# A change to a kernel

A Trainium2 kernel in raw Bass. Each change is traced through the code before it is run; then its result is given, and at the end why.

## The inputs

From the reference program:

~~~python
kernel_name = 'mk_xattn_ffn_d2_seqx_r8_5e05f7'
~~~

The reference program's inputs, by name, type and shape:

~~~text
x: float32 [128, 64, 128]
ctx_1024: float32 [128, 64, 128]
mask_BxS2_bf0: bool [128, 64]
L0_xattn_Wq: float32 [128, 128]
L0_xattn_bq: float32 [128]
L0_xattn_Wk: float32 [128, 128]
L0_xattn_bk: float32 [128]
L0_xattn_Wv: float32 [128, 128]
L0_xattn_bv: float32 [128]
L0_xattn_Wo: float32 [128, 128]
L0_xattn_bo: float32 [128]
L0_ffn_norm_scale: float32 [128]
L0_ffn_gate_w: float32 [32, 128]
L0_ffn_gate_b: float32 [32]
L0_ffn_w1: float32 [32, 256, 128]
L0_ffn_b1: float32 [32, 256]
L0_ffn_w2: float32 [32, 128, 128]
L0_ffn_b2: float32 [32, 128]
L1_xattn_Wq: float32 [128, 128]
L1_xattn_bq: float32 [128]
L1_xattn_Wk: float32 [128, 128]
L1_xattn_bk: float32 [128]
L1_xattn_Wv: float32 [128, 128]
L1_xattn_bv: float32 [128]
L1_xattn_Wo: float32 [128, 128]
L1_xattn_bo: float32 [128]
L1_ffn_gate_w: float32 [8, 128]
L1_ffn_w1: float32 [8, 352, 128]
L1_ffn_w3: float32 [8, 352, 128]
L1_ffn_w2: float32 [8, 128, 352]
~~~

## The kernel

This version passes the check below. Parts that the changes do not touch are left out, as marked.

~~~python
from contextlib import ExitStack
from functools import partial
import concourse.bass as bass
from concourse import mybir
F32 = mybir.dt.float32
BF16 = mybir.dt.bfloat16
I32 = mybir.dt.int32
U32 = mybir.dt.uint32
U8 = mybir.dt.uint8
ALU = mybir.AluOpType
ACT = mybir.ActivationFunctionType
AX = mybir.AxisListType
P = 128
B, S, D = 128, 64, 128
HEADS = 16
HD = D // HEADS
TOKENS = B * S
TILES = TOKENS // P
ITERS = TILES // 2
UNITS = 4
SCALE = float(HD) ** -0.5
EPS = 1e-5
MASKED = -1e30
E0, K0, F0 = 32, 4, 128
E1, K1, F1 = 8, 2, 352
F1_BLOCKS = [128, 128, 96]
# ... lines 27 to 33 stand in the diff
        self.n = m * 2 + c
        self.half = m + c // 2
        self.par = c % 2
        self.g = self.n + base
    def at(self, k):
        return Step(self.m, self.c + k, self.base)
    def first(self, k):
        return isinstance(self.g, int) and self.g < k
# ... lines 42 to 44 left out
def build(nc, a, out, xs, ys, bias_parts):
    with ExitStack() as ctx:
# ... lines 47 to 50 left out
        bank = [ctx.enter_context(nc.psum_tensor(f"bank{i}", [P, 512], F32)) for i in range(8)]
# ... lines 52 to 59 left out
        ident = sb("ident", [P, P])
        head_of = sb("head_of", [P, 4])
        before = sb("before", [P, P], BF16)
        ones_b = sb("ones_b", [P, P], BF16)
        seq_of = sb("seq_of", [2, P], BF16)
        mask_rows = sb("mask_rows", [2, TILES, S], BF16)
        cos = sb("cos", [P, S])
        sin = sb("sin", [P, S])
# ... lines 68 to 76 left out
        arena = sb("arena", [P, ARENA])
        place = [0]
        def carve(width, dt=F32):
            lo = place[0]
            place[0] += width if dt in (F32, I32, U32) else (width + 1) // 2
            assert place[0] <= ARENA, place[0]
            v = arena[:, lo:place[0]]
            return v if dt == F32 else v.bitcast(dt)
        def carve2(width, dt=F32):
            return [carve(width, dt) for _ in range(2)]
# ... lines 87 to 96 left out
        mask_u8 = arena[0:2, 256:256 + TILES * S // 4].bitcast(U8)
        with nc.Block() as block:
            @block.sync
            def _(sp):
                row = lambda x: x.rearrange("(a n) -> a n", a=1).broadcast_to([P, D])
                col = lambda x: x.rearrange("(n a) -> n a", a=1)
                loads = [(ident[:], a["ident"]), (head_of[:], a["head_of"]), (wide_t, a["before"]),
# ... lines 104 to 106 left out
                         (gate_b[:], a["L0_ffn_gate_b"].rearrange("(a n) -> a n", a=1).broadcast_to([P, E0])),
# ... lines 108 to 120 left out
            @block.vector
            def _(dve):
                nc.vector.memset(zeros[:], 0.0)
                nc.vector.memset(ones_b[:], 1.0)
                nc.vector.memset(ones_f[:], 1.0)
                nc.vector.memset(power[:], -0.5)
                dve.wait_ge(const_in, 16 * N_CONST)
                nc.vector.tensor_copy(before[:], wide_t)
                nc.vector.tensor_copy(seq_of[:], arena[0:2, 4096:4096 + P])
                nc.vector.tensor_scalar(mask_rows[:].rearrange("b i s -> b (i s)"), mask_u8, MASKED, None,
                                        ALU.mult).then_inc(setup_dve, 1)
                dve.wait_ge(setup_dve, 1)
            @block.gpsimd
            def _(pool):
                for q in range(2):
                    nc.gpsimd.memset(Vbd[q][:], 0.0).then_inc(setup_pool, 1)
                pool.wait_ge(setup_pool, 2)
                for q in range(2):
                    nc.gpsimd.memset(Vbd[q][0:64, :, :, 0, HD:HD + 1], 1.0)
                    nc.gpsimd.memset(Vbd[q][64:128, :, :, 1, HD:HD + 1], 1.0).then_inc(setup_pool, 1)
                pool.wait_ge(setup_pool, 4)
# ... lines 142 to 148 left out
        filled = sem("filled")
        gathered = [sem(f"gathered{q}") for q in range(2)]
        names = ("stats_a", "moments_a", "eps_a", "rstd_a", "normed", "cx_psum", "cx", "v_psum", "vbd", "qk_psum",
# ... lines 152 to 165 stand in the diff
            Sc = carve2(512)
            Pt = carve2(512)
            AO = carve2(2 * HEADS * (HD + 1))
            rec = carve2(2 * HEADS)
            aon = carve2(2 * D)
            aoT = carve2(2 * D)
            xb = carve2(2 * D)
            z = None if layer else carve2(2 * D)
            t = carve2(2 * D)
            tT = carve2(2 * D)
            lg, tp, ta = carve2(2 * (E1 if layer else E0)), carve2(16), carve2(16, U32)
            small = {n: carve2(w) for n, w in (("st_a", 12), ("mv_a", 4), ("ve_a", 2), ("rs_a", 2), ("st_r", 12),
                                               ("mv_r", 4), ("ve_r", 2), ("rs_r", 2), ("ms", 2), ("ms1", 2),
                                               ("ms2", 2), ("r2", 2))}
            gb = carve2(2 * K0 * D) if layer else None
            gi = carve2(2 * K0, I32) if layer else None
            wq, wk, wv, wo = (Wm[:, 4 * layer + n, :] for n in range(4))
            bq, bk = bias_t[:, 2 * layer:2 * layer + 1], bias_t[:, 2 * layer + 1:2 * layer + 2]
            bv, bo = bias_r[:, 3 * layer, :], bias_r[:, 3 * layer + 1, :]
            n_e = E1 if layer else E0
            gw = gate_w[:, E0:E0 + E1] if layer else gate_w[:, 0:E0]
            S_, T_, O_, M_, P_ = bank[0:2], bank[2:4], bank[4:6], bank[6], bank[7]
            base = layer * ITERS
            def tiles(buf, i):
                return buf[:, bass.ds(i.n * 2, 2), :]
# ... lines 191 to 204 stand in the diff
                    def load(i):
                        q = i.par
                        if not i.first(2):
# ... lines 208 to 212 left out
                    load(Step(0, 0, base))
                    load(Step(0, 1, base))
# ... lines 215 to 217 left out
                    with sp.Fori(1, ITERS // 2) as m:
                        for c in range(2):
                            i = Step(m, c, base)
# ... lines 221 to 224 left out
                    if not layer:
                        sp.wait_ge(filled, 16 * ITERS)
                    if layer:
                        sp.dma_start(W1a, a["w13_1"]).then_inc(expert_in, 16)
                        sp.dma_start(W1b[:, :, :], a["w2_1"]).then_inc(expert_in, 16)
                @block.gpsimd
                def _(pool):
# ... lines 232 to 238 stand in the diff
                            if not (isinstance(nx.n, int) and nx.n < 2):
                                pool.wait_ge(s["combined"], nx.n - 1)
                            nc.gpsimd.tensor_copy(gi[q].rearrange("p (i k) -> p i k", i=2),
                                                  tiles(slot, nx)).then_inc(s["index_copied"], 1)
                            hold(pool, s["index_copied"], nx.n + 1)
# ... lines 244 to 248 left out
                        if prep:
# ... lines 250 to 252 left out
                            nc.gpsimd.tensor_scalar(ve, small["mv_a"][q].rearrange("p (i c) -> p i c", i=2)[:, :, 1],
                                                    EPS, None, ALU.add).then_inc(s["eps_a"], 1)
                            pool.wait_ge(s["eps_a"], nx.g + 1)
                            nc.gpsimd.tensor_tensor(rs, ve, power[:], ALU.pow).then_inc(s["rstd_a"], 1)
                        if post:
                            q = pv.par
                            if not pv.first(2):
                                hold(pool, s["added"], pv.g - 1)
# ... lines 261 to 275 stand in the diff
                            var = mv.rearrange("p (i c) -> p i c", i=2)[:, :, 1]
                            hold(pool, s["moments_r"], pv.g + 1)
                            nc.gpsimd.tensor_scalar(ve, var, EPS, None, ALU.add).then_inc(s["pool_r"], 1)
                            pool.wait_ge(s["pool_r"], pv.g + 1)
                            nc.gpsimd.tensor_tensor(rs, ve, power[:], ALU.pow).then_inc(s["rstd_r"], 1)
                            if not layer:
                                ms, ms1, ms2 = small["ms"][q], small["ms1"][q], small["ms2"][q]
                                pool.wait_ge(s["rstd_r"], pv.g + 1)
                                nc.gpsimd.tensor_tensor(ms, rs, rs, ALU.mult).then_inc(s["ms_r"], 1)
                                pool.wait_ge(s["ms_r"], pv.g * 4 + 1)
                                nc.gpsimd.tensor_tensor(ms1, ms, var, ALU.mult).then_inc(s["ms_r"], 1)
                                hold(pool, s["ms_r"], pv.g * 4 + 2)
# ... lines 288 to 293 stand in the diff
                                                        z[q].rearrange("p (i d) -> p i d", i=2), ALU.add)
# ... lines 295 to 301 stand in the diff
                                                  ).then_inc(s["top_kept"], 1)
                    bodies(pool, body)
                @block.vector
                def _(dve):
# ... lines 306 to 315 left out
                    def normalise(i, dst, mv, rs):
                        q = i.par
                        for j in range(2):
                            last = nc.vector.tensor_scalar(
                                dst[q][:, j * D:(j + 1) * D],
                                X[:, bass.ds(i.n * 2 + j, 1), :].rearrange("p i d -> p (i d)"),
                                mv[q][:, 2 * j:2 * j + 1], rs[q][:, j:j + 1], ALU.subtract, ALU.mult)
                        return last
                    def combine(i):
                        q = i.par
                        dve.wait_ge(gathered[q], (i.half + 1) * 16 * 2 * K0)
                        for k in range(K0):
                            for j in range(2):
                                xt = X[:, bass.ds(i.n * 2 + j, 1), :].rearrange("p i d -> p (i d)")
                                at = (j * K0 + k) * D
                                last = nc.vector.scalar_tensor_tensor(
                                    xt, gb[q][:, at:at + D], wts[:, bass.ds(i.n * 2 + j, 1), k], xt,
                                    ALU.mult, ALU.add)
# ... lines 334 to 336 left out
                        last.then_inc(s["combined"], 1)
                    def score_unit(i, r):
                        g4 = i.g * UNITS
                        dve.wait_ge(s["score_psum"], g4 + r + 1)
                        src = S_[r % 2][:, :].rearrange("p (h k) -> p h k", k=S)
                        m8 = mx[:, 8 * r:8 * r + 8]
                        nc.vector.tensor_reduce(m8, src, AX.X, ALU.max).then_inc(s["score_max"], 1)
                        dve.wait_ge(s["score_max"], g4 + r + 1)
# ... lines 345 to 352 stand in the diff
                            q = pp.par
                            dst = lg[q][:, 0:2 * n_e].rearrange("p (i e) -> p i e", i=2)
                            if layer:
                                nc.vector.tensor_copy(dst, src).then_inc(s["logits"], 1)
                            else:
                                nc.vector.tensor_tensor(dst, src, gate_b[:].unsqueeze(1).broadcast_to([P, 2, E0]),
                                                        ALU.add).then_inc(s["logits"], 1)
                            hold(dve, s["logits"], pp.g + 1)
                            for j in range(2):
                                nc.vector.max(tp[q][:, 8 * j:8 * j + 8], lg[q][:, j * n_e:(j + 1) * n_e]
                                              ).then_inc(s["top8"], 1)
                            hold(dve, s["top8"], pp.g * 2 + 2)
                            for j in range(2):
                                last_ = nc.vector.max_index(ta[q][:, 8 * j:8 * j + 8], tp[q][:, 8 * j:8 * j + 8],
                                                            lg[q][:, j * n_e:(j + 1) * n_e])
                            last_.then_inc(s["chosen"], 1)
                        if post:
# ... lines 370 to 372 left out
                            nc.vector.reciprocal(rec[q].unsqueeze(2), ao[:, :, HD:HD + 1]).then_inc(s["o_recip"], 1)
                            dve.wait_ge(s["o_recip"], pv.g + 1)
                            nc.vector.tensor_tensor(aon[q].rearrange("p (h c) -> p h c", c=HD), ao[:, :, 0:HD],
                                                    rec[q].unsqueeze(2).broadcast_to([P, 2 * HEADS, HD]),
                                                    ALU.mult).then_inc(s["o_normed"], 1)
                        if prep:
                            if layer:
                                combine(nx)
                                hold(dve, s["combined"], nx.n + 1)
# ... lines 382 to 384 left out
                        if units:
                            score_unit(i, 0)
                        if prep:
                            dve.wait_ge(s["rstd_a"], nx.g + 1)
                            normalise(nx, xn, small["mv_a"], small["rs_a"]).then_inc(s["normed"], 1)
                        if units:
                            score_unit(i, 1)
                            score_unit(i, 2)
                        if post:
# ... lines 394 to 396 left out
                            nc.vector.tensor_tensor(tiles(X, pv), P_[:, 0:2 * D].rearrange("p (i d) -> p i d", i=2),
                                                    xb[q].rearrange("p (i d) -> p i d", i=2),
                                                    ALU.add).then_inc(s["added"], 1)
                            hold(dve, s["added"], pv.g + 1)
                            stats(pv, small["st_r"], small["mv_r"], "stats_r", "moments_r")
                        if units:
                            score_unit(i, 3)
                        if prep:
                            q = nx.par
                            dve.wait_ge(s["v_psum"], nx.g + 1)
                            for u in range(2):
                                rows = slice(64 * u, 64 * u + 64)
                                src = M_[rows, :].rearrange("p (b h u d) -> p h b u d", b=4, u=2, d=HD)[:, :, :, u, :]
                                bvv = bv[rows, :].rearrange("p (h u d) -> p h u d", u=2, d=HD)[:, :, u, :]
                                last_ = nc.vector.tensor_tensor(
                                    Vbd[q][rows, :, :, u, 0:HD], src,
                                    bvv.unsqueeze(2).broadcast_to([64, 8, 4, HD]), ALU.add)
                            last_.then_inc(s["vbd"], 1)
                        if prep and layer:
                            q = nx.par
                            dve.wait_ge(s["rot"], nx.n + 1)
                            for buf, tab in ((QKe, cos), (QKr, sin)):
                                v = buf.rearrange("p (b s) -> p b s", s=S)
# ... lines 420 to 431 stand in the diff
                                normalise(pv, z, small["mv_r"], small["rs_r"]).then_inc(s["z"], 1)
                                dve.wait_ge(s["z"], pv.g + 1)
                                dve.wait_ge(s["ms_r"], pv.g * 4 + 4)
                                for j in range(2):
                                    last_ = nc.vector.scalar_tensor_tensor(
                                        t[q][:, j * D:(j + 1) * D], z[q][:, j * D:(j + 1) * D],
                                        small["r2"][q][:, j:j + 1], bias_r[:, 2, :], ALU.mult, ALU.mult)
                                last_.then_inc(s["t_ready"], 1)
                    bodies(dve, body)
                @block.scalar
                def _(act):
                    def project(dst, src_bank, b0, b1):
                        nc.scalar.activation(dst[:, 0:2 * D], src_bank[:, 0:2 * D], ACT.Identity, bias=b0)
                        return nc.scalar.activation(dst[:, 2 * D:4 * D], src_bank[:, 2 * D:4 * D], ACT.Identity,
                                                    bias=b1)
                    def exps(i, r):
# ... lines 448 to 455 stand in the diff
                        if units:
                            exps(i, 0)
                        if prep:
                            act.wait_ge(s["cx_psum"], nx.g + 1)
                            nc.scalar.activation(CX[nx.par], M_[:, :], ACT.Copy).then_inc(s["cx"], 1)
                        if units:
                            exps(i, 1)
                            exps(i, 2)
                        if prep:
                            act.wait_ge(s["qk_psum"], nx.g + 1)
                            if layer:
                                if not (isinstance(nx.n, int) and nx.n < 1):
                                    act.wait_ge(s["rope"], nx.n)
                                project(QKe, P_, bq, bk).then_inc(s["qk"], 1)
# ... lines 470 to 481 stand in the diff
                                for b in range(2):
                                    rows = slice(64 * b, 64 * b + 64)
                                    c = 2 * (HD + 1)
                                    src = O_[w][rows, 0:16 * c].rearrange("p (h b c) -> p h b c", h=8, b=2)[:, :, b, :]
                                    dst = AO[i.par][rows, w * 8 * c:(w + 1) * 8 * c].rearrange("p (h c) -> p h c", h=8)
                                    last_ = nc.scalar.activation(dst, src, ACT.Copy)
                            last_.then_inc(s["o_copied"], 1)
                    bodies(act, body)
                @block.tensor
                def _(pe):
                    def scores(i, r):
                        g4 = i.g * UNITS
                        if not (isinstance(g4, int) and g4 + r < 2):
                            (pe.wait_ge if layer else partial(hold, pe))(s["centred"], g4 + r - 1)
                        sbk = S_[r % 2]
                        if not layer:
                            nc.tensor.matmul(sbk[:, :].rearrange("p (w j k) -> p w j k", w=2, j=4), seq_of[:],
# ... lines 499 to 511 stand in the diff
                        pe.wait_ge(s["centred"], i.g * UNITS + r + 1)
                        for k in range(4):
                            last = nc.tensor.transpose(T_[r % 2][:, k * P:(k + 1) * P],
                                                       Sc[r % 2][:, k * P:(k + 1) * P], ident[:])
                        last.then_inc(s["t_psum"], 1)
                    def values(i, r):
                        if r == 0:
                            pe.wait_ge(s["vbd"], i.g + 1)
                            if not i.first(1):
                                pe.wait_ge(s["o_copied"], i.g)
                        pe.wait_ge(s["probs"], i.g * UNITS + r + 1)
                        c = 4 * (HD + 1)
                        for w in range(2):
                            for jj in range(2):
                                hp = 2 * r + jj
                                k = 2 * w + jj
                                last = nc.tensor.matmul(
                                    O_[w][:, c * hp:c * hp + c], Pt[r % 2][:, k * P:(k + 1) * P],
# ... lines 530 to 536 stand in the diff
                            scores(i, 0)
                            scores(i, 1)
# ... lines 539 to 546 stand in the diff
                            last_.then_inc(s["ot_psum"], 1)
                        if units:
                            turn(i, 0)
                            scores(i, 2)
                        if prep:
                            q = nx.par
                            pe.wait_ge(ctx_in[q], (nx.half + nx.base // 2 + 1) * 16)
# ... lines 554 to 561 stand in the diff
                                last_ = nc.tensor.transpose(M_[:, (2 + w) * P:(3 + w) * P],
                                                            xn[q][:, w * P:(w + 1) * P], ident[:])
                            last_.then_inc(s["cx_psum"], 1)
                        if units:
                            values(i, 0)
                            turn(i, 1)
# ... lines 568 to 574 stand in the diff
                            scores(i, 3)
                            values(i, 1)
                        if prep:
                            q = nx.par
                            pe.wait_ge(s["cx"], nx.g + 1)
                            for b in range(4):
                                for u in range(2):
                                    last_ = nc.tensor.matmul(M_[64 * u:64 * u + 64, b * P:(b + 1) * P],
                                                             CX[q][:, b * S:(b + 1) * S], wv, start=True, stop=True)
                            last_.then_inc(s["v_psum"], 1)
                        if units:
                            turn(i, 2)
                        if prep:
                            q = nx.par
                            if post:
                                pe.wait_ge(s["added"], pv.g + 1)
                            nc.tensor.matmul(P_[:, 0:2 * D], wq, CX[q][:, 2 * D:4 * D], start=True, stop=True)
                            nc.tensor.matmul(P_[:, 2 * D:4 * D], wk, CX[q][:, 0:2 * D], start=True, stop=True
                                             ).then_inc(s["qk_psum"], 1)
                        if units:
                            values(i, 2)
                        if prep and layer:
                            pe.wait_ge(s["qk"], nx.g + 1)
                            nc.tensor.matmul(P_[:, 0:2 * D], Wm[:, 8, :], CX[q][:, 2 * D:4 * D], start=True, stop=True)
                            nc.tensor.matmul(P_[:, 2 * D:4 * D], Wm[:, 9, :], CX[q][:, 0:2 * D], start=True, stop=True
# ... lines 600 to 624 stand in the diff
        chained = [0]
        hot = sem("hot")
        ranks = sem("ranks")
# ... lines 628 to 635 left out
        def slots(layer):
# ... lines 637 to 641 left out
            oh = [carve(TE, BF16) for _ in range(K)]
            CT, INC, POS = (carve(TE) for _ in range(3))
# ... lines 644 to 664 left out
            with nc.Block() as block:
                @block.gpsimd
                def _(pool):
                    nc.gpsimd.iota(iota_e, pattern=[[1, E]], base=0, channel_multiplier=0,
                                   allow_small_or_imprecise_dtypes=True).then_inc(slot_iota, 1)
                    nc.gpsimd.iota(start_of_tile, pattern=[[P, NT]], base=0, channel_multiplier=0,
                                   allow_small_or_imprecise_dtypes=True).then_inc(slot_iota, 1)
                @block.vector
                def _(dve):
# ... lines 674 to 678 left out
                    link(nc.vector.tensor_tensor(ik(expw), top[:, :, 0:K],
                                                 top[:, :, 0:1].broadcast_to([P, TILES, K]), ALU.subtract))
                    dve.wait_ge(slot_iota, 2 * layer + 2)
                    for k in range(K):
                        nc.vector.tensor_tensor(ie(oh[k]), iota_e.unsqueeze(1).broadcast_to([P, TILES, E]),
                                                ik(at_f)[:, :, k:k + 1].broadcast_to([P, TILES, E]),
                                                ALU.is_equal).then_inc(hot, 1)
                    dve.wait_ge(expo, layer + 1)
                    link(nc.vector.tensor_reduce(wsum, ik(expw), AX.X, ALU.add))
                    link(nc.vector.reciprocal(wrec, wsum))
                    link(nc.vector.tensor_tensor(wts[:, :, 0:K], ik(expw),
                                                 wrec.unsqueeze(2).broadcast_to([P, TILES, K]), ALU.mult))
# ... lines 691 to 737 left out
                def _(act):
                    act.wait_ge(chain, chained_before + 1)
                    nc.scalar.activation(expw, expw, ACT.Exp).then_inc(expo, 1)
                @block.tensor
                def _(pe):
                    for k in range(K):
                        pe.wait_ge(hot, layer * K0 + k + 1)
                        for c in range(chunks):
                            nc.tensor.matmul(bank[c][:, :], before[:], oh[k][:, 512 * c:512 * c + 512],
                                             start=(k == 0), stop=(k == K - 1))
                            last = nc.tensor.matmul(bank[4 + c][:, :], ones_b[:], oh[k][:, 512 * c:512 * c + 512],
                                                    start=(k == 0), stop=(k == K - 1))
                    last.then_inc(ranks, 1)
                    pe.wait_ge(at_least, layer + 1)
                    dst = bank[7] if not layer else bank[1]
                    nc.tensor.matmul(dst[0:1, 0:NT], ones_b[0:E, 0:1], ge[0:E, :], start=True, stop=True
                                     ).then_inc(owner, 1)
        def dispatch(layer):
            K = K1 if layer else K0
            place[0] = 0
            rows = carve2(GROUP * D)
            idx = carve2(GROUP * K, I32)
            count = TILES // GROUP
            base = layer * (TILES // GROUP)
            with nc.Block() as block:
                @block.scalar
                def _(act):
                    def move(i, skip):
                        q = i.par
                        if not skip:
                            act.wait_ge(scattered[q], i.half * 16 * GROUP * K + done[layer])
                        nc.scalar.activation(rows[q].rearrange("p (i d) -> p i d", i=GROUP),
                                             T[:, bass.ds(i.n * GROUP, GROUP), :], ACT.Copy).then_inc(moved[q], 1)
                    move(Step(0, 0), True)
                    move(Step(0, 1), True)
                    with act.Fori(1, count // 2) as m:
                        for c in range(2):
                            move(Step(m, c), False)
                @block.gpsimd
                def _(pool):
# ... lines 778 to 799 left out
        def load_and_store(block, XE, YE, groups, base):
            @block.sync
            def _(sp):
                def load(i):
                    if not i.first(2):
                        sp.wait_ge(e["xt_psum"], i.g - 1)
                    sp.dma_start(XE[i.par].rearrange("p (c d) -> p c d", c=GROUP),
                                 xs_rows[bass.ds(i.n, 1)].rearrange("a p c d -> p (a c) d")
                                 ).then_inc(slots_in[i.par], 16)
                load(Step(0, 0, base))
                load(Step(0, 1, base))
                with sp.Fori(1, groups // 2) as m:
                    for c in range(2):
                        load(Step(m, c, base))
            @block.gpsimd
            def _(pool):
                def store(i):
                    hold(pool, e["y"], i.g + 1)
                    pool.dma_start(ys_rows[bass.ds(i.n, 1)].rearrange("a p c d -> p (a c) d"),
                                 YE[i.par].rearrange("p (c d) -> p c d", c=GROUP)
                                 ).then_inc(results_out[i.par], 16)
                with pool.Fori(0, groups // 2) as m:
                    for c in range(2):
                        store(Step(m, c, base))
                for q in range(2):
                    pool.wait_ge(results_out[q], 16 * (groups + base) // 2)
        def pipeline(eng, groups, base, body):
            at = lambda k: Step(0, k, base)
# ... lines 828 to 837 left out
        def transposed_rows(i, pe, XE, A_):
            pe.wait_ge(slots_in[i.par], (i.half + i.base // 2 + 1) * 16)
# ... lines 840 to 849 left out
        def experts0():
# ... lines 851 to 859 left out
            with nc.Block() as block:
                @block.sync
                def _(sp):
                    sp.dma_start(part_f[:, 0:256], a["b1_0"]).then_inc(b_in, 16)
                    sp.dma_start(part_f[:, 256:384], a["L0_ffn_b2"]).then_inc(b_in, 16)
                    for n in range(3):
                        sp.wait_ge(b_moved, 1 + 2 * n if n < 2 else 4)
                        sp.dma_start(bias_parts[n], parts[n]).then_inc(b_in, 16)
                    sp.wait_ge(b_in, 80)
                    sp.dma_start(b12, bias_parts).then_inc(b_in, 16)
                    sp.wait_ge(b_in, 96)
                    sp.wait_ge(expert_in, 32)
                @block.vector
                def _(dve):
                    dve.wait_ge(b_in, 32)
                    nc.vector.tensor_copy(parts[0], part_f).then_inc(b_moved, 1)
                    dve.wait_ge(b_moved, 1)
                    nc.vector.tensor_tensor(rest, part_f, parts[0], ALU.subtract).then_inc(b_moved, 1)
                    dve.wait_ge(b_moved, 2)
                    nc.vector.tensor_copy(parts[1], rest).then_inc(b_moved, 1)
                    dve.wait_ge(b_moved, 3)
                    nc.vector.tensor_tensor(parts[2], rest, parts[1], ALU.subtract).then_inc(b_moved, 1)
            with nc.Block() as block:
                load_and_store(block, XE, YE, groups, 0)
                @block.tensor
                def _(pe):
# ... lines 886 to 933 left out
                def _(act):
                    def body(i, ahead, main, behind):
                        nx, pv = i.at(1), i.at(-1)
                        if ahead:
                            act.wait_ge(e["xt_psum"], nx.g + 1)
                            nc.scalar.activation(XT[nx.par], A_[nx.par][:, :], ACT.Copy).then_inc(e["xt"], 1)
                        if behind:
                            act.wait_ge(e["ht_psum"], pv.g + 1)
                            nc.scalar.activation(AT[pv.par], C_[:, :], ACT.Copy).then_inc(e["ht"], 1)
                        if main:
                            act.wait_ge(e["clipped"], i.g * 2 + 2)
                            nc.scalar.activation(AG[i.par], GL[i.par], ACT.Gelu_apprx_sigmoid).then_inc(e["gated"], 1)
                    pipeline(act, groups, 0, body)
                @block.vector
                def _(dve):
                    def body(i, ahead, main, behind):
                        pv = i.at(-1)
                        if main:
                            for half in range(2):
                                dve.wait_ge(e["h_psum"], i.g * 2 + half + 1)
                                h = H_[2 * i.par + half][:, :].rearrange("p (c u f) -> p c u f", c=2, u=2)
                                at = slice(half * 256, half * 256 + 256)
# ... lines 956 to 970 left out
        def experts1():
            groups = SLOT_TILES[1] // GROUP
            base = SLOT_TILES[0] // GROUP
# ... lines 974 to 978 left out
            with nc.Block() as block:
                load_and_store(block, XE, YE, groups, base)
                def tiles_of(eng, body):
                    at = lambda k: Step(0, k, base)
# ... lines 983 to 998 left out
                def _(pe):
                    own = {}
                    def body(i, c, lag1, lag2, main, ahead):
# ... lines 1002 to 1039 left out
                        if ahead:
                            nx = i.at(1)
                            pe.wait_ge(slots_in[nx.par], (nx.half + base // 2 + 1) * 16)
# ... lines 1043 to 1049 left out
                def _(act):
                    def body(i, c, lag1, lag2, main, ahead):
                        if main:
                            act.wait_ge(e1["h1_psum"], i.n * GROUP + c + 1)
                            nc.scalar.activation(SI[c % 2], H_[2 * (c % 2)][:, 0:F1], ACT.Silu
                                                 ).then_inc(e1["silu1"], 1)
                        if lag1:
                            j, d = back(i, c, 1)
                            count = j.n * GROUP + d
                            act.wait_ge(e1["ht1_psum"], count + 1)
                            nc.scalar.activation(AT[d % 2][:, 0:2 * P], C_[:, 0:2 * P], ACT.Copy)
                            nc.scalar.activation(AT[d % 2][0:96, 2 * P:3 * P], C_[0:96, 2 * P:3 * P], ACT.Copy
                                                 ).then_inc(e1["ht1"], 1)
                        if ahead:
                            nx = i.at(1)
                            act.wait_ge(e["xt_psum"], nx.g + 1)
                            nc.scalar.activation(XT[nx.par], A_[:, :], ACT.Copy).then_inc(e["xt"], 1)
                    tiles_of(act, body)
                @block.vector
                def _(dve):
                    def body(i, c, lag1, lag2, main, ahead):
                        if main:
                            dve.wait_ge(e1["silu1"], i.n * GROUP + c + 1)
                            nc.vector.tensor_tensor(HM[c % 2], H_[2 * (c % 2) + 1][:, 0:F1], SI[c % 2], ALU.mult
                                                    ).then_inc(e1["hidden1"], 1)
                        if lag2:
                            j, d = back(i, c, 2)
                            if d == GROUP - 1:
                                dve.wait_ge(e1["y1_psum"], j.n + 1)
                                if not (isinstance(j.n, int) and j.n < 2):
                                    dve.wait_ge(results_out[j.par], (j.half + base // 2) * 16)
                                nc.vector.tensor_copy(YE[j.par], Y_[j.par][:, :]).then_inc(e["y"], 1)
                    tiles_of(dve, body)
# ... lines 1083 to 1086 left out
        def finish():
# ... lines 1088 to 1092 left out
            with nc.Block() as block:
                @block.gpsimd
                def _(pool):
# ... lines 1096 to 1113 left out
                def _(dve):
                    def add(i, skip):
# ... lines 1116 to 1119 left out
                        for k in range(K1):
                            for j in range(2):
                                xt = X[:, bass.ds(i.n * 2 + j, 1), :].rearrange("p i d -> p (i d)")
                                at = (j * K1 + k) * D
# ... lines 1124 to 1136 left out
                def _(sp):
                    with sp.Fori(0, ITERS // 2) as m:
                        for c in range(2):
                            i = Step(m, c)
                            sp.wait_ge(final_sum, (i.n + 1) * K1)
                            sp.dma_start(out_rows[:, bass.ds(i.n * 2, 2), :],
                                         res[i.par].rearrange("p (i d) -> p i d", i=2)).then_inc(stored[i.par], 16)
                    for q in range(2):
                        sp.wait_ge(stored[q], 16 * ITERS // 2)
# ... lines 1146 to 1201 left out
~~~

## The check

Each version is built for the chip and then run in the instruction-level simulator with its race detector on. The run must end, and the outputs must be finite and agree with the reference within bounds. A version can fail by a data race, a semaphore race, a deadlock, NaN or inf, wrong values, a read of memory that it has not written, or a refusal by the build. The simulator fills memory that was never written with NaN and refuses most reads of bytes that still belong to an earlier tile.

## Change 1, to the kernel above

~~~diff
--- before.py
+++ after.py
@@ -27,7 +27,7 @@
 SLOT_TILES = [TOKENS * K0 // P + E0, TOKENS * K1 // P + E1]
 GROUP = 4
 LIMIT = 7.0
-ARENA = 13824
+ARENA = 15360
 class Step:
     def __init__(self, m, c, base=0):
         self.m, self.c, self.base = m, c, base
@@ -152,14 +152,15 @@
                  "qk", "rot_psum", "rot", "rope_mul", "rope", "kbd", "score_psum", "score_max", "centred", "t_psum",
                  "probs", "o_psum", "o_copied", "o_recip", "o_normed", "ot_psum", "ot", "wo_psum", "x_plus_bo",
                  "added", "stats_r", "moments_r", "pool_r", "rstd_r", "ms_r", "z", "t_ready", "t_kept", "tt_psum", "tt",
-                 "gate_psum", "logits", "top8", "chosen", "top_kept", "index_copied", "combined")
+                 "gate_psum", "logits", "top8", "chosen", "top_kept", "index_copied", "combined", "q_zero")
         s = {n: sem(n) for n in names}
         def attention(layer):
             place[0] = 0
             ctx_t = carve2(2 * D)
             xn = carve2(2 * D)
             CX = carve2(4 * D)
-            QK = carve2(4 * D)
+            Qz = carve2(UNITS * 2 * D)
+            Kt = carve2(2 * D)
             QKe, QKr = carve(4 * D), carve(4 * D)
             Kbd = carve2(1024)
             mx = carve(32)
@@ -191,14 +192,21 @@
             def bodies(eng, body):
                 at = lambda k: Step(0, k, base)
                 for n in (-1, 0, 1, 2, 3):
-                    body(at(n), True, 0 <= n, 1 <= n, 2 <= n)
+                    body(at(n), True, 0 <= n, 1 <= n, 2 <= n, 3 <= n)
                 with eng.Fori(2, (ITERS - 2) // 2) as m:
                     for c in range(2):
-                        body(Step(m, c, base), True, True, True, True)
-                body(at(ITERS - 2), True, True, True, True)
-                body(at(ITERS - 1), False, True, True, True)
-                body(at(ITERS), False, False, True, True)
-                body(at(ITERS + 1), False, False, False, True)
+                        body(Step(m, c, base), True, True, True, True, True)
+                body(at(ITERS - 2), True, True, True, True, True)
+                body(at(ITERS - 1), False, True, True, True, True)
+                body(at(ITERS), False, False, True, True, True)
+                body(at(ITERS + 1), False, False, False, True, True)
+                body(at(ITERS + 2), False, False, False, False, True)
+            with nc.Block() as block:
+                @block.vector
+                def _(dve):
+                    for q in range(2):
+                        nc.vector.memset(Qz[q], 0.0).then_inc(s["q_zero"], 1)
+                    dve.wait_ge(s["q_zero"], 2 * layer + 2)
             with nc.Block() as block:
                 @block.sync
                 def _(sp):
@@ -232,7 +240,7 @@
                     def rsqrt(out_, src, src_sem, value, mid, mid_sem, done):
                         pool.wait_ge(src_sem, value)
                         nc.gpsimd.tensor_scalar(mid, src, EPS, None, ALU.add).then_inc(mid_sem, 1)
-                    def body(i, prep, units, post, last):
+                    def body(i, prep, units, post, route, last):
                         nx, pv = i.at(1), i.at(-1)
                         if layer and prep:
                             q = nx.par
@@ -261,15 +269,6 @@
                             nc.gpsimd.tensor_tensor(xb[q].rearrange("p (i d) -> p i d", i=2), tiles(X, pv),
                                                     bo.unsqueeze(1).broadcast_to([P, 2, D]),
                                                     ALU.add).then_inc(s["x_plus_bo"], 1)
-                        if prep:
-                            q = nx.par
-                            pool.wait_ge(s["rope"] if layer else s["qk"], (nx.n if layer else nx.g) + 1)
-                            kk = QK[q][:, 2 * D:4 * D].rearrange("p (b k) -> p b k", b=4)
-                            nc.gpsimd.tensor_tensor(
-                                Kbd[q].rearrange("p (b j k) -> p b j k", b=4, j=4),
-                                kk.unsqueeze(2).broadcast_to([P, 4, 4, S]),
-                                head_of[:].unsqueeze(1).unsqueeze(3).broadcast_to([P, 4, 4, S]),
-                                ALU.mult).then_inc(s["kbd"], 1)
                         if post:
                             q = pv.par
                             mv, ve, rs = small["mv_r"][q], small["ve_r"][q], small["rs_r"][q]
@@ -288,6 +287,17 @@
                                 nc.gpsimd.tensor_scalar(ms2, ms1, EPS, None, ALU.add).then_inc(s["ms_r"], 1)
                                 pool.wait_ge(s["ms_r"], pv.g * 4 + 3)
                                 nc.gpsimd.tensor_tensor(small["r2"][q], ms2, power[:], ALU.pow).then_inc(s["ms_r"], 1)
+                        if prep:
+                            q = nx.par
+                            pool.wait_ge(s["rope"] if layer else s["qk"], (nx.n if layer else nx.g) + 1)
+                            kk = Kt[q].rearrange("p (b k) -> p b k", b=4)
+                            nc.gpsimd.tensor_tensor(
+                                Kbd[q].rearrange("p (b j k) -> p b j k", b=4, j=4),
+                                kk.unsqueeze(2).broadcast_to([P, 4, 4, S]),
+                                head_of[:].unsqueeze(1).unsqueeze(3).broadcast_to([P, 4, 4, S]),
+                                ALU.mult).then_inc(s["kbd"], 1)
+                        if post:
+                            q = pv.par
                             hold(pool, s["t_ready"], pv.g + 1)
                             if not layer:
                                 nc.gpsimd.tensor_tensor(tiles(X, pv), tiles(X, pv),
@@ -295,7 +305,7 @@
                             nc.gpsimd.tensor_copy(tiles(T, pv), t[q].rearrange("p (i d) -> p i d", i=2)
                                                   ).then_inc(s["t_kept"], 1)
                         if last:
-                            pp = i.at(-2)
+                            pp = i.at(-3)
                             pool.wait_ge(s["chosen"], pp.g + 1)
                             nc.gpsimd.tensor_copy(tiles(top, pp), tp[pp.par].rearrange("p (i e) -> p i e", i=2))
                             nc.gpsimd.tensor_copy(tiles(top_at, pp), ta[pp.par].rearrange("p (i e) -> p i e", i=2)
@@ -345,8 +355,8 @@
                         nc.vector.tensor_tensor(Sc[r % 2].rearrange("p (h k) -> p h k", k=S), src,
                                                 m8.unsqueeze(2).broadcast_to([P, 8, S]),
                                                 ALU.subtract).then_inc(s["centred"], 1)
-                    def body(i, prep, units, post, last):
-                        nx, pv, pp = i.at(1), i.at(-1), i.at(-2)
+                    def body(i, prep, units, post, route, last):
+                        nx, pv, pp = i.at(1), i.at(-1), i.at(-3)
                         if last:
                             dve.wait_ge(s["gate_psum"], pp.g + 1)
                             src = P_[:, 0:2 * n_e].rearrange("p (i e) -> p i e", i=2)
@@ -420,12 +430,18 @@
                                 nc.vector.tensor_tensor(v, v, tab[:].unsqueeze(1).broadcast_to([P, 8, S]),
                                                         ALU.mult).then_inc(s["rope_mul"], 1)
                             dve.wait_ge(s["rope_mul"], nx.n * 2 + 2)
-                            nc.vector.tensor_tensor(QK[q], QKe, QKr, ALU.add).then_inc(s["rope"], 1)
+                            nc.vector.tensor_tensor(Kt[q], QKe[:, 2 * D:4 * D], QKr[:, 2 * D:4 * D], ALU.add)
+                            for r in range(UNITS):
+                                rows = slice(32 * r, 32 * r + 32)
+                                last_ = nc.vector.tensor_tensor(Qz[q][rows, r * 2 * D:(r + 1) * 2 * D],
+                                                                QKe[rows, 0:2 * D], QKr[rows, 0:2 * D], ALU.add)
+                            last_.then_inc(s["rope"], 1)
                         if post:
                             q = pv.par
                             dve.wait_ge(s["rstd_r"], pv.g + 1)
                             if not pv.first(2):
                                 dve.wait_ge(s["t_kept"], pv.g - 1)
+                                dve.wait_ge(s["tt_psum"], pv.g - 1)
                             if layer:
                                 normalise(pv, t, small["mv_r"], small["rs_r"]).then_inc(s["t_ready"], 1)
                             else:
@@ -448,8 +464,8 @@
                         act.wait_ge(s["t_psum"], i.g * UNITS + r + 1)
                         nc.scalar.activation(Pt[r % 2], T_[r % 2][:, :], ACT.Exp, scale=SCALE
                                              ).then_inc(s["probs"], 1)
-                    def body(i, prep, units, post, last):
-                        nx, pv = i.at(1), i.at(-1)
+                    def body(i, prep, units, post, route, last):
+                        nx, pv, pp = i.at(1), i.at(-1), i.at(-2)
                         if post:
                             act.wait_ge(s["ot_psum"], pv.g + 1)
                             nc.scalar.activation(aoT[pv.par], P_[:, 0:2 * D], ACT.Copy).then_inc(s["ot"], 1)
@@ -470,12 +486,17 @@
                                 act.wait_ge(s["rot_psum"], nx.n + 1)
                                 project(QKr, P_, bias_t[:, 4:5], bias_t[:, 5:6]).then_inc(s["rot"], 1)
                             else:
-                                project(QK[nx.par], P_, bq, bk).then_inc(s["qk"], 1)
+                                nc.scalar.activation(Kt[nx.par], P_[:, 2 * D:4 * D], ACT.Identity, bias=bk)
+                                for r in range(UNITS):
+                                    rows = slice(32 * r, 32 * r + 32)
+                                    last_ = nc.scalar.activation(Qz[nx.par][rows, r * 2 * D:(r + 1) * 2 * D],
+                                                                 P_[rows, 0:2 * D], ACT.Identity, bias=bq[rows, :])
+                                last_.then_inc(s["qk"], 1)
                         if units:
                             exps(i, 3)
-                        if post:
-                            act.wait_ge(s["tt_psum"], pv.g + 1)
-                            nc.scalar.activation(tT[pv.par], M_[:, 0:2 * D], ACT.Copy).then_inc(s["tt"], 1)
+                        if route:
+                            act.wait_ge(s["tt_psum"], pp.g + 1)
+                            nc.scalar.activation(tT[pp.par], M_[:, 0:2 * D], ACT.Copy).then_inc(s["tt"], 1)
                         if units:
                             act.wait_ge(s["o_psum"], i.g + 1)
                             for w in range(2):
@@ -499,13 +520,13 @@
                                              mask_rows[:, bass.ds(i.n * 2, 2), :].unsqueeze(2)
                                              .broadcast_to([2, 2, 4, S]), start=True, stop=False,
                                              skip_group_check=True)
-                        rows = slice(32 * r, 32 * r + 32)
                         for w in range(2):
                             for b in range(2):
                                 sq = 2 * w + b
                                 last = nc.tensor.matmul(
                                     sbk[64 * b:64 * b + 64, 256 * w:256 * w + 256],
-                                    QK[i.par][rows, 64 * sq:64 * sq + 64], Kbd[i.par][rows, 256 * sq:256 * sq + 256],
+                                    Qz[i.par][:, 256 * r + 64 * sq:256 * r + 64 * sq + 64],
+                                    Kbd[i.par][:, 256 * sq:256 * sq + 256],
                                     start=bool(layer), stop=True, skip_group_check=True)
                         last.then_inc(s["score_psum"], 1)
                     def turn(i, r):
@@ -530,7 +551,7 @@
                                     Vbd[i.par][:, hp, 2 * w:2 * w + 2, :, :], start=True, stop=True)
                         if r == UNITS - 1:
                             last.then_inc(s["o_psum"], 1)
-                    def body(i, prep, units, post, last):
+                    def body(i, prep, units, post, route, last):
                         nx, pv, pp = i.at(1), i.at(-1), i.at(-2)
                         if units:
                             pe.wait_ge(s["kbd"], i.g + 1)
@@ -539,8 +560,8 @@
                         if post:
                             q = pv.par
                             pe.wait_ge(s["o_normed"], pv.g + 1)
-                            if not pv.first(1):
-                                pe.wait_ge(s["logits"], pv.g)
+                            if not pv.first(2):
+                                pe.wait_ge(s["logits"], pv.g - 1)
                             for w in range(2):
                                 last_ = nc.tensor.transpose(P_[:, w * P:(w + 1) * P], aon[q][:, w * P:(w + 1) * P],
                                                             ident[:])
@@ -554,8 +575,8 @@
                             pe.wait_ge(s["normed"], nx.g + 1)
                             if not nx.first(1):
                                 pe.wait_ge(s["vbd"], nx.g)
-                            if not nx.first(3):
-                                pe.wait_ge(s["tt"], nx.g - 2)
+                            if not nx.first(4):
+                                pe.wait_ge(s["tt"], nx.g - 3)
                             for w in range(2):
                                 nc.tensor.transpose(M_[:, w * P:(w + 1) * P], ctx_t[q][:, w * P:(w + 1) * P], ident[:])
                             for w in range(2):
@@ -568,7 +589,7 @@
                         if post:
                             pe.wait_ge(s["ot"], pv.g + 1)
                             for w in range(2):
-                                last_ = nc.tensor.matmul(P_[:, w * P:(w + 1) * P], aoT[q_(pv)][:, w * P:(w + 1) * P],
+                                last_ = nc.tensor.matmul(P_[:, w * P:(w + 1) * P], aoT[pv.par][:, w * P:(w + 1) * P],
                                                          wo, start=True, stop=True)
                             last_.then_inc(s["wo_psum"], 1)
                         if units:
@@ -600,25 +621,28 @@
                                              ).then_inc(s["rot_psum"], 1)
                         if units:
                             turn(i, 3)
-                        if post:
-                            pe.wait_ge(s["t_ready"], pv.g + 1)
+                        if route:
+                            pe.wait_ge(s["t_ready"], pp.g + 1)
                             if prep:
                                 pe.wait_ge(s["vbd"], nx.g + 1)
                             for w in range(2):
                                 last_ = nc.tensor.transpose(M_[:, w * P:(w + 1) * P],
-                                                            t[pv.par][:, w * P:(w + 1) * P], ident[:])
+                                                            t[pp.par][:, w * P:(w + 1) * P], ident[:])
                             last_.then_inc(s["tt_psum"], 1)
                         if units:
                             values(i, 3)
-                        if post:
-                            pe.wait_ge(s["tt"], pv.g + 1)
+                        if route:
+                            pe.wait_ge(s["tt"], pp.g + 1)
                             if prep:
                                 pe.wait_ge(s["rot"] if layer else s["qk"], (nx.n if layer else nx.g) + 1)
+                            elif post:
+                                pe.wait_ge(s["added"], pv.g + 1)
+                            else:
+                                pe.wait_ge(s["logits"], pp.g)
                             for w in range(2):
                                 last_ = nc.tensor.matmul(P_[:, w * n_e:(w + 1) * n_e],
-                                                         tT[pv.par][:, w * P:(w + 1) * P], gw, start=True, stop=True)
+                                                         tT[pp.par][:, w * P:(w + 1) * P], gw, start=True, stop=True)
                             last_.then_inc(s["gate_psum"], 1)
-                    q_ = lambda i: i.par
                     bodies(pe, body)
         combine_step = sem("combine_step")
         chain = sem("chain")
~~~

### Trace

1. The diff, hunk by hunk.
- `ARENA` goes 13824 to 15360 words.
- Semaphore `q_zero` is added; `QK` becomes `Qz = carve2(UNITS * 2 * D)` and `Kt = carve2(2 * D)`.
- `bodies` gains `route` and a further body at ITERS + 2; a block zeroes `Qz`.
- Pool: new signature; the `Kbd` product moves below the r2 chain and reads `Kt`; `last` handles `i.at(-3)`.
- DVE: `pp = i.at(-3)`; rope writes `Kt` and four bands of `Qz`; a `tt_psum` wait is added.
- ACT: Q is projected into four bands; the `tT` copy moves to `route`, two back.
- PE: scores contract over 128 rows; `logits`, `tt`, `added` waits are renumbered; t transpose and gate go to `route`; `q_(pv)` becomes `pv.par`.

2. Space in the arena. `QK` took 2 x 512 = 1024 words. `Qz` takes 2 x 1024 = 2048 and `Kt` 2 x 256 = 512, a rise of 1536. 13824 + 1536 = 15360, so the carve assertion holds if it held before. SBUF grows by 6 KiB per partition; the full total cannot be formed from the printed lines.

3. Are the zeros of `Qz` real and ordered? Two memsets per layer reach `q_zero` 2, then 4, and the wait is `2 * layer + 2`. They sit in a block of their own ahead of the attention block. Later writes touch only rows 32r..32r+31 in columns 256r..256r+255. The score matmul for r reads columns 256r + 64sq over all rows: the band plus zeros, against a fully written finite `Kbd`. For r = 3, sq = 3 the slice ends at 1024, in bounds. Sums are unchanged.

4. Operands. ACT writes start at partitions 0/32/64/96 with `P_` and `bq` cut by the same rows. In layer 1 both DVE inputs `QKe[rows]` and `QKr[rows]` start in one quadrant, as the Trainium skill's Vector engine page asks. K = 128, M = 64, N = 256 stays within a bank.

5. Can `Qz` or `Kt` be overwritten while read? ACT in body i writes parity i+1 after `qk_psum >= nx.g + 1`. PE issues that after scores(i-1), which read the same parity, and PE matmuls complete in program order according to the Trainium skill's PSUM page. `Kt` of i-1 was read for `kbd`, which PE awaited before scores(i-1). In layer 1, `rot` descends from a still later matmul. Both hold.

6. Schedule, ITERS = 32. Body -1 prepares 0; body 1 posts 0; body 2 routes 0; body 3 finishes 0. The loop m = 2..14 gives bodies 4..29, then 30. Body 31 has no prep. Body 32 posts 31, routes 30, finishes 29. Body 33 has only route (31) and last (30). Body 34 has only last (31). Every item is covered once.

7. Bank M_. In body 3, PE waits `tt >= nx.g - 3` = 1, covering the routed item 0 from body 2. A middle body 10 waits 8, item 7, routed in body 9. The transpose of t waits `vbd >= nx.g + 1`, so DVE has finished with V. Without prep, PE's own `tt` wait in the preceding route frees the bank.

8. Bank P_. Body 3 waits `logits >= 1`, the gate of item 0. Body 10 waits 8, item 7. Gate writes wait `qk`/`rot` with prep, `added` in bodies 31 and 32, and in body 33 `logits >= 31`, item 30, written in body 32. No overlap of engines on P_ appears.

9. Could `t` be overwritten early? DVE in body 10 writes parity of item 9 and waits `tt_psum >= 8`, item 7; `t_kept >= 8` covers Pool. Closed.

10. Does the new order deadlock? Pool now needs `moments_r` before `Kbd`. That follows `added`, from `wo_psum` in the same PE body, which needs no new kbd. `qk_psum` waits on `added` too. DVE at body i waits for the gate of i-3 from PE body i-1; its inputs are t_ready from DVE body i-2, vbd from DVE body i-1, and ACT's tt. No cycle.

11. `tp` and `ta` have two copies. DVE's `nc.vector.max(tp[q]...)` and `max_index(ta[q]...)` wait only on `gate_psum`, `logits` and `top8`; nothing waits on `top_kept`. What keeps them behind Pool's `tensor_copy(tiles(top, pp), tp[pp.par]...)` of the item two earlier? In body 10, DVE writes item 7. Pool copied item 5 at the end of Pool body 8. DVE body 9 waited `rstd_a` of item 10, issued in Pool body 9 after that copy. Steady state is ordered through this incidental path.

12. The tail of the same question. DVE body 33 writes `tp[0]` for item 30; Pool copied item 28 in Pool body 31, and DVE body 32 waited `rstd_r` of item 31 from Pool body 32. Ordered. DVE body 34 writes `tp[1]` for item 31. The conflicting reader is Pool's copy of item 29, at the end of Pool body 32. DVE's last waits on Pool are in body 32: `rstd_r` of item 31, `t_kept` of item 29 and, in layer 0, `ms_r` of item 31. All these increments precede Pool's `if last` copy in that body. In bodies 33 and 34, prep, units and post are false, so the left-out lines under those flags do not execute there.

13. Is there an indirect path? DVE body 34 waits `gate_psum` of 31. PE body 33 behind it waits `t_ready` 31 (DVE), `tt` 31 (ACT) and `logits` 30 (DVE). ACT body 33 waits only `tt_psum`. None descends from a Pool instruction after the copy of 29; `top_kept` has no waiter on these paths. Before the change, item 31 was finished in body 33 and item 29 copied in Pool body 31, with DVE body 32 waiting on Pool body 32. Removing post from the penultimate bodies while lengthening the lag drops that order. `tp[1]` and `ta[1]` are left with DVE writes and Pool reads unordered, first at the end of layer 0 and again in layer 1.

14. Weighing. Numbers, banks, zeros, counts and termination come out sound. The forecast is a data race between DVE's top-8 writes for item 31 and Pool's copies for item 29. In practice Pool would usually finish first, so values may look right, but the race detector judges order and not luck.

Verdict before the run: it fails with a data race (chance of passing: 12 in 100).

### Result

The version failed with a data race.

~~~text
RaceCondition: Single-core race (core 0)
WRITE(arena) without proper synchronization with prior op READ(arena) which is Pool instruction #454, but this WRITE is only synchronized with Pool instructions through #451.
Prior Instruction I-507 :  PL TensorCopy wait:S[chosen]>=30 out=[dt.float32@top_set+464:[[512, 128], [1, 16]]] in=[dt.float32@arena_set+13616:[[15360, 128], [1, 16]]] 
Current Instruction I-1152 : DVE Max out=[dt.float32@arena_set+13616:[[15360, 128], [1, 8]]] in=[dt.float32@arena_set+13536:[[15360, 128], [1, 32]]]  update:S[top8]++1
~~~

## Trying a fix

Steps 12 and 13 found it: `chosen` >= 30 marks Pool #454 as item 29's copy of `tp[1]`; DVE I-1152 is item 31's Max onto arena 13616, synchronized with Pool only through #451. The repair needs a wait on `top_kept` in the two bodies without `post`.

~~~diff
--- before.py
+++ after.py
@@ -369,4 +369,6 @@
                                                         ALU.add).then_inc(s["logits"], 1)
                             hold(dve, s["logits"], pp.g + 1)
+                            if not post:
+                                dve.wait_ge(s["top_kept"], pp.g - 1)
                             for j in range(2):
                                 nc.vector.max(tp[q][:, 8 * j:8 * j + 8], lg[q][:, j * n_e:(j + 1) * n_e]
~~~

Item 31 now waits for count 30, item 29's second copy, so Pool order covers both `tp` and `ta`; layer 1 waits for 62. Pool's copy needs nothing from DVE later than body 32, so no cycle forms. Earlier bodies keep the order through `rstd_a` or `rstd_r`. No space is added. The remaining risk is a fault in layer 1 or later that this early stop hid. Chance of passing: 85 in 100.

The patched version passed the check.

The run confirms that the `top_kept` wait removes the race, and no second fault followed; the patched version was not run on a chip. It cures the fault and keeps the change whole. The cause's "needs a wait on `top_kept` in the two bodies without `post`" is too wide: bodies -1 and 0 lack `post` too, and only body 34 needs it, since step 12 shows body 33 ordered. The added wait sits under `if last`, so it runs in bodies 33 and 34 alone, and in body 33 it is redundant. Earlier bodies still rely on incidental waits.

## Why change 1 failed

The rule comes from the message and the code: a write on one engine must be ordered after an earlier read of the same bytes on another engine. In the kernel before the change, the copy of 29 sat in body 31, ahead of the `rstd_r` that DVE awaited in body 32.

The Trainium skill's architecture page says the engines run independently and that unsynchronised access is a real hazard, so a chip could store item 31's scores as item 29's. This was not run on a chip.

The trace in hindsight. Steps 12 and 13 decided it. The steady-state argument of step 11 recounts correctly.

Step 13 is false in "Removing post from the penultimate bodies". Body 33 already had `post` False before the change. The change adds body 34 and moves the copy of 29 from body 31 to body 32.

Step 1 is false where it lists the `added` wait as renumbered: the `added` wait before the gate matmul is new, and so is the `logits` wait beside it. Neither bears on the race.

Step 14's "Pool would usually finish first" is a guess. The patched version settles the doubts on space, banks, zeros and deadlock for the simulator, since it differs only by the added wait. The trace named no second fault.

To carry over. When a change lengthens the lag of a pipeline's last stage, redo the drain bodies for each double buffer that has no reuse wait of its own: find what orders the next write behind the reading engine, directly or through other engines, and check that the awaited increment comes after the read.
